# A change to a kernel

A Trainium2 kernel in raw Bass. Each change is traced through the code before it is run; then its result is given, and at the end why.

## The inputs

From the reference program:

~~~python
kernel_name = 'mk_cond_resid_d4_seqx_r4_1d0675'
~~~

The reference program's inputs, by name, type and shape:

~~~text
x: float32 [32, 256, 256]
cond_512: float32 [32, 128]
L0_cond_down_project: float32 [256, 64]
L0_cond_down_gamma: float32 [128, 64]
L0_cond_down_beta: float32 [128, 64]
L0_cond_up_project: float32 [64, 256]
L0_cond_up_gamma: float32 [128, 256]
L0_cond_up_beta: float32 [128, 256]
L1_cond_weight: float32 [256, 256]
L1_cond_bias: float32 [256]
L1_cond_affine_w: float32 [256, 128]
L1_cond_affine_b: float32 [256]
L2_cond_k_aff_w: float32 [256, 128]
L2_cond_k_aff_b: float32 [256]
L2_cond_k_w: float32 [256, 256]
L2_cond_k_b: float32 [256]
L2_cond_o_aff_w: float32 [256, 128]
L2_cond_o_aff_b: float32 [256]
L2_cond_o_w: float32 [256, 256]
L2_cond_o_b: float32 [256]
L3_cond_W_dec: float32 [128, 7710]
L3_cond_b_dec: float32 [7710]
L3_cond_V: float32 [30, 256]
~~~

## The kernel

This version passes the check below. Parts that the changes do not touch are left out, as marked.

~~~python
from contextlib import ExitStack
import numpy as np
import concourse.bass as bass
from concourse import mybir
F32 = mybir.dt.float32
ALU = mybir.AluOpType
ACT = mybir.ActivationFunctionType
AX = mybir.AxisListType
P = 128
C = 2
H, DH = 16, 16
G = 8
NG = 32
NQ = 4
NC = 4
CLAMP = 256.0
EPS = 1e-8
SETUP = 11392
UNROLL = 6
PA_STYLE1, PA_STYLEK, PA_DEMOD1, PA_N = 0, 2, 4, 6
PB_STYLEO, PB_DEMODO, PB_ULAST, PB_U = 0, 2, 4, 5
def build(nc, xT, condT, from_cond, w3T, columns, dproj, uproj, kb, wdec, bdec, bdec_last, vmat, ident, outT):
    B, _, _, S = xT.shape
    D = C * P
    HID = uproj.shape[0]
    K = vmat.shape[0]
    CD = condT.shape[0]
    GAIN = float(np.float32(1.0) / np.sqrt(CD).astype(np.float32))
    SCALE = 1.0 / float(np.sqrt(DH))
    KP = HID // 2 + 2
    PB_N = PB_U + C * K
    NROW = 2 * HID + 2 * D + D
    R_DG, R_DB, R_UG, R_UB, R_DK = 0, HID, 2 * HID, 2 * HID + D, 2 * HID + 2 * D
    W = C * S
    assert W == 512 and S == 2 * P and D == H * DH
    with ExitStack() as ctx:
        def sb(name, shape, dt=F32):
            return ctx.enter_context(nc.sbuf_tensor(name, shape, dt))
        def psum(name):
            return ctx.enter_context(nc.psum_tensor(name, [P, W], F32))
        def sem(name):
            return ctx.enter_context(nc.semaphore(name))
        rows_dram = nc.dram_tensor("rows_dram", [B, NROW], F32).ap()
        v_dram = nc.dram_tensor("v_dram", [2, P, W], F32).ap()
        cond = sb("cond", [CD, B])
# ... lines 46 to 51 left out
        bds, bdl = sb("bds", [P, C, K]), sb("bdl", [P, 1])
        vms = sb("vms", [P, D])
        idn = sb("idn", [P, P])
        pa_all, pb_all = sb("pa_all", [P, B, PA_N]), sb("pb_all", [P, B, PB_N])
        bc = sb("bc", [P, 2, NROW])
        pa, pb = sb("pa", [P, PA_N]), sb("pb", [P, 2, PB_N])
        wd, wu = sb("wd", [P, C, HID]), sb("wu", [HID, D])
        w1, wk, wo = sb("w1", [P, C, D]), sb("wk", [P, 2, C, D]), sb("wo", [P, 2, C, D])
        xin = sb("xin", [P, 2, W])
        hid = sb("hid", [HID, S])
# ... lines 62 to 73 left out
        x3 = sb("x3", [P, 2, W])
        rr = sb("rr", [P, S])
        at = (D + 1) * K
        wds = su[:, 0:at]
# ... lines 78 to 80 left out
        rows = su[0:B, at:at + NROW]
        at += NROW
        rk0, rk1 = su[0:B, at:at + D], su[0:B, at + D:at + 2 * D]
        at += 2 * D
        def setup_columns(at, n):
            return su[:, at:at + n * C * B].rearrange("p (n c b) -> p n c b", n=n, c=C)
        sty, sty2 = setup_columns(at, 3), setup_columns(at + 3 * C * B, 3)
        at += 6 * C * B
        dem, dt1, dt2 = (setup_columns(at + 2 * C * B * n, 2) for n in range(3))
        assert at + 6 * C * B <= SETUP
        gbd, gbu = fcs[:, 3 * D:3 * D + 2 * HID], fcs[:, 3 * D + 2 * HID:]
        ps_h, ps_f, ps_1, ps_k = (psum(n) for n in ("ps_h", "ps_f", "ps_1", "ps_k"))
        ps_o = ps_k
        ps_g = ctx.enter_context(nc.psum_tensor("ps_g", [P, 4, W], F32))
        ps_s, ps_t, ps_a, ps_l = (ps_g[:, n, :] for n in range(4))
        LOW, LOWP = slice(HID, HID + K), slice(HID, HID + KP)
        ld_cond, ld_w3, ld_small = sem("ld_cond"), sem("ld_w3"), sem("ld_small")
        ld_gamma, ld_wdec = sem("ld_gamma"), [sem("ld_wdec0"), sem("ld_wdec1")]
        bc0_ready, bc1_ready = sem("bc0_ready"), sem("bc1_ready")
        rows_out = sem("rows_out")
        x_in = [sem("x_in0"), sem("x_in1")]
        bc_in = [sem("bc_in0"), sem("bc_in1")]
        out_st = [sem("out_st0"), sem("out_st1")]
        bk_in, bv_in, v_out = ([sem(n + "0"), sem(n + "1")] for n in ("bk_in", "bv_in", "v_out"))
        zero_m, zero_k, zero_v = sem("zero_m"), sem("zero_k"), sem("zero_v")
        su_pe, su_act, su_dve = sem("su_pe"), sem("su_act"), sem("su_dve")
        dec_done, dec_turned, dec_out = sem("dec_done"), sem("dec_turned"), sem("dec_out")
        pa_ready, pb_ready, w1_ready, wo_ready = sem("pa_ready"), sem("pb_ready"), sem("w1_ready"), sem("wo_ready")
        pb0_ready = sem("pb0_ready")
        wd_half, wu_half, wk_half = sem("wd_half"), sem("wu_half"), sem("wk_half")
        wd_ready, wu_ready, wk_ready = sem("wd_ready"), sem("wu_ready"), sem("wk_ready")
        down_done, up_done, l1_done, key_done = sem("down_done"), sem("up_done"), sem("l1_done"), sem("key_done")
        hid_ready, x1_ready, y1_ready, yc_ready, x2_ready = (
            sem("hid_ready"), sem("x1_ready"), sem("y1_ready"), sem("yc_ready"), sem("x2_ready"))
        kx_ready, ct_ready, km_ready, vt_ready = sem("kx_ready"), sem("ct_ready"), sem("km_ready"), sem("vt_ready")
        s_done, max_ready, sd_ready, ex_ready = sem("s_done"), sem("max_ready"), sem("sd_ready"), sem("ex_ready")
        sum_ready, inv_ready, pr_ready = sem("sum_ready"), sem("inv_ready"), sem("pr_ready")
        pt_ready, am_ready = sem("pt_ready"), sem("am_ready")
        av_done, on_ready, t_done, ot_ready = sem("av_done"), sem("on_ready"), sem("t_done"), sem("ot_ready")
        o_done, z_ready, x3_ready = sem("o_done"), sem("z_ready"), sem("x3_ready")
        o_half, x2o_ready, x3_half = sem("o_half"), sem("x2o_ready"), sem("x3_half")
        l3_half, xo_half = sem("l3_half"), sem("xo_half")
        r_done, rr_ready, l3_done, xo_ready = sem("r_done"), sem("rr_ready"), sem("l3_done"), sem("xo_ready")
        def after(eng, s, b, per=1):
            if isinstance(b, int) and b < 0:
                return
            eng.wait_ge(s, (b + 1) * per if per > 1 else b + 1)
        def pair_count(b, par):
            return (b - par) * 8 + 16
        def quarters_count(b, slot):
            return (b - slot) * (8 * NQ) + 16 * NQ
        N_SMALL = 7
        SU_STY, SU_STY2, SU_VARK, SU_ROWS, SU_VAR1, SU_DEMOD1, SU_PAIR, SU_VARO, SU_DEMODO, SU_LAST = 1, 2, 3, 7, 8, 13, 16, 17, 22, 23
        SA_SQK, SA_SQ, SA_ROOTK, SA_ROWS, SA_STY, SA_PA0, SA_ROOT1, SA_ROOTO = 1, 2, 3, 4, 5, 6, 7, 8
        SP_STY, SP_BC0, SP_VARK, SP_ROWS, SP_VAR1, SP_BC1, SP_DK, SP_VARO, SP_LAST = 1, 2, 3, 4, 5, 6, 7, 8, 9
        FIRST, LAST = 8, 26
        assert (LAST - FIRST) % UNROLL == 0 and LAST + 5 < B
        def has(b):
            return not isinstance(b, int) or 0 <= b < B
        def steps(eng, step):
            for i in range(-4, FIRST):
                step(i, i % UNROLL)
            with eng.Fori(FIRST, LAST - UNROLL + 1, UNROLL) as i:
                for j in range(UNROLL):
                    step(i + j, (FIRST + j) % UNROLL)
            for i in range(LAST, B - 3):
                step(i, i % UNROLL)
        block = ctx.enter_context(nc.Block())
        @block.sync
        def _(sp):
            sp.dma_start(cond[:, :], condT).then_inc(ld_cond, 16)
            sp.dma_start(fcs[:, 0:3 * D], from_cond[:, 0:3 * D]).then_inc(ld_cond, 16)
            sp.dma_start(cols[:, :, :], columns).then_inc(ld_cond, 16)
            sp.dma_start(w3s[:, :, :, :], w3T).then_inc(ld_w3, 16)
            small = [(dpj[:, :, :], dproj), (upj[:, :], uproj), (kbr[:, :], kb.to_broadcast([P, D])),
                     (bds[:, :, :], bdec), (bdl[LOW, :], bdec_last), (vms[LOW, :], vmat), (idn[:, :], ident)]
            assert len(small) == N_SMALL
            sp.wait_ge(zero_m, 1)
            for dst, src in small:
                sp.dma_start(dst, src).then_inc(ld_small, 16)
            sp.dma_start(xin[:, 0, :], xT[0].rearrange("p c s -> p (c s)")).then_inc(x_in[0], 16)
            sp.dma_start(xin[:, 1, :], xT[1].rearrange("p c s -> p (c s)")).then_inc(x_in[1], 16)
            sp.wait_ge(su_act, SA_ROWS)
            sp.dma_start(rows_dram[:, 0:R_DK], rows[:, 0:R_DK]).then_inc(rows_out, 16)
            sp.wait_ge(su_dve, SU_ROWS)
            sp.dma_start(rows_dram[:, R_DK:], rows[:, R_DK:]).then_inc(rows_out, 16)
            sp.wait_ge(rows_out, 32)
            def load(b, par):
                after(sp, x1_ready, b - 2)
                sp.dma_start(xin[:, par, :], xT[b].rearrange("p c s -> p (c s)")).then_inc(x_in[par], 16)
                if b >= 4:
                    after(sp, wk_ready, b - 2)
                after(sp, wd_ready, b - 2)
                after(sp, wu_ready, b - 2)
                sp.dma_start(bc[:, par, :], rows_dram[b:b + 1, :].to_broadcast([P, NROW])).then_inc(bc_in[par], 16)
            load(2, 0)
            load(3, 1)
            def keys_to_diagonal(b, slot):
                after(sp, ct_ready, b)
                after(sp, s_done, b - 2)
                for q in range(1 if b == B - 1 else 2):
                    for a in range(2):
                        part = slice(64 * q + a, 64 * q + 64, 2)
                        sp.dma_start(bk[part, slot, 2 * q + a, :], ct[part, :]).then_inc(bk_in[slot], 16)
            def values_out(b, slot):
                after(sp, vt_ready, b)
                if b >= 2:
                    sp.wait_ge(bv_in[slot], quarters_count(b - 2, slot))
                sp.dma_start(v_dram[slot], vt[:, slot, :]).then_inc(v_out[slot], 16)
            def values_to_diagonal(b, slot):
                sp.wait_ge(v_out[slot], pair_count(b, slot))
                after(sp, av_done, b - 2)
                by_quadrant = v_dram[slot].rearrange("(q r) (c f) -> c r q f", q=NQ, c=NC)
                for c in range(NC):
                    sp.dma_start(bv[32 * c:32 * c + 32, slot, c, :].rearrange("r (q f) -> r q f", q=NQ), by_quadrant[c]).then_inc(bv_in[slot], 16)
# ... lines 196 to 209 left out
            for c in range(C):
                sp.wait_ge(*((xo_half, 1) if c == 0 else (xo_ready, B)))
                sp.dma_start(outT[B - 1][:, c, :], xo[(B - 1) % 2][:, c * S:(c + 1) * S]).then_inc(out_st[(B - 1) % 2], 16)
            sp.wait_ge(out_st[0], 16 * B // 2)
            sp.wait_ge(out_st[1], 16 * B // 2 + 16)
        @block.tensor
        def _(pe):
            pe.wait_ge(ld_cond, 16 * 3)
            for n in range(3):
                for c in range(C):
                    mm = pe.matmul(ps_h[:, (n * C + c) * B:(n * C + c + 1) * B], afs[n][:, c * P:(c + 1) * P],
                                   cond[:, :], start=True, stop=True, skip_group_check=True)
            mm.then_inc(su_pe, 1)
            first, second = (cond[:, b:b + 1].to_broadcast([CD, P]) for b in range(2))
            pe.wait_ge(ld_gamma, 16)
            pe.matmul(ps_f[:, 0:2 * HID], first, gbd, start=True, stop=True)
            pe.matmul(ps_1[:, :], first, gbu, start=True, stop=True).then_inc(su_pe, 1)
            pe.wait_ge(su_act, SA_SQK)
            pe.wait_ge(su_dve, SU_STY2)
            for c in range(C):
                mm = pe.matmul(ps_g[0:B, 0, 0:D], sty2[:, 1, c, :], x3[:, 0, c * D:(c + 1) * D],
                               start=(c == 0), stop=(c == C - 1))
            mm.then_inc(su_pe, 1)
            pe.matmul(ps_g[0:B, 1, 0:2 * HID], cond[:, :], gbd, start=True, stop=True)
            pe.matmul(ps_g[0:B, 2, :], cond[:, :], gbu, start=True, stop=True).then_inc(su_pe, 1)
            pe.wait_ge(su_act, SA_SQ)
            pe.wait_ge(ld_small, 16 * N_SMALL)
            def second_scales():
                pe.wait_ge(su_act, SA_ROWS)
                pe.matmul(ps_g[:, 2, 0:2 * HID], second, gbd, start=True, stop=True)
                pe.matmul(ps_l, second, gbu, start=True, stop=True).then_inc(su_pe, 1)
            def first_key_demodulations():
                pe.wait_ge(su_dve, SU_ROWS)
                for b in range(2):
                    mm = pe.matmul(ps_g[:, 0, b * D:(b + 1) * D], idn[0:B, b:b + 1].to_broadcast([B, P]), rows[:, R_DK:R_DK + D],
                                   start=True, stop=True)
                mm.then_inc(su_pe, 1)
            def variances(out, n, sq):
                for o in range(C):
                    for c in range(C):
                        mm = pe.matmul(out[:, o * B:(o + 1) * B], sq[:, c * D + o * P:c * D + (o + 1) * P], sty2[:, n, c, :],
                                       start=(c == 0), stop=(c == C - 1), skip_group_check=True)
                mm.then_inc(su_pe, 1)
            def decoder(c):
                pe.wait_ge(ld_wdec[c], 16 * 4)
                after(pe, dec_turned, c - 1)
                of_half = wds[:, c * P * K:(c + 1) * P * K].rearrange("p (q h n) -> p q h n", q=4, h=2)
                for h in range(2):
                    for q in range(4):
                        mm = pe.matmul(ps_g[32 * q:32 * q + 32, 2 + h, 0:16 * K], cond[:, :],
                                       of_half[:, q, h, :], start=True, stop=True, skip_group_check=True)
                mm.then_inc(dec_done, 1)
            def decoder_last():
                pe.matmul(ps_h[LOW, 0:B], wds[:, D * K:(D + 1) * K], cond[:, :], start=True, stop=True,
                          skip_group_check=True).then_inc(su_pe, 1)
            def last_row(b):
                return min(b, B - 1) if isinstance(b, int) else b
            def down_and_l3_in(b, par, b3, slot):
                if has(b):
                    after(pe, wd_ready, b)
                    pe.wait_ge(x_in[par], pair_count(b, par))
                    after(pe, hid_ready, b - 1)
                last = isinstance(b3, int) and b3 >= B - 2
                if has(b3):
                    after(pe, pb_ready, b3)
                    if last:
                        pe.wait_ge(x3_half, b3 - (B - 3))
                    else:
                        after(pe, x3_ready, b3)
                    after(pe, rr_ready, b3 - 1)
                for c in range(C):
                    if last and c == 1:
                        after(pe, x3_ready, b3)
                    if has(b):
                        for n in range(HID // 32):
                            mm = pe.matmul(ps_h[32 * n:32 * n + 32, 0:S], wd[:, c, 32 * n:32 * n + 32], xin[:, par, c * S:(c + 1) * S],
                                           start=(c == 0), stop=(c == C - 1), skip_group_check=True)
                        if c == C - 1:
                            mm.then_inc(down_done, 1)
                    if has(b3):
                        mm = pe.matmul(ps_h[LOW, 0:S], pb[:, slot, PB_U + c * K:PB_U + (c + 1) * K], x3[:, slot, c * S:(c + 1) * S],
                                       start=(c == 0), stop=(c == C - 1), skip_group_check=True)
                        if c == C - 1:
                            mm.then_inc(r_done, 1)
            def up_and_l3_out(b, b3):
                if has(b):
                    after(pe, wu_ready, b)
                    after(pe, hid_ready, b)
                    after(pe, x1_ready, b - 1)
                if has(b3):
                    after(pe, rr_ready, b3)
                    after(pe, xo_ready, b3 - 1)
                for c in range(C):
                    if has(b):
                        mm = pe.matmul(ps_f[:, c * S:(c + 1) * S], wu[:, c * P:(c + 1) * P], hid[:, :],
                                       start=True, stop=True, skip_group_check=True)
                        if c == C - 1:
                            mm.then_inc(up_done, 1)
                    if has(b3):
                        last = isinstance(b3, int) and b3 == B - 1
                        if last and c == 1:
                            after(pe, ot_ready, b3)
                        mm = pe.matmul((ps_t if last and c == 1 else ps_l)[:, c * S:(c + 1) * S], vms[LOWP, c * P:(c + 1) * P], rr[LOWP, :],
                                       start=True, stop=True, skip_group_check=True)
                        if c == C - 1:
                            mm.then_inc(l3_done, 1)
                        elif isinstance(b3, int) and b3 == B - 1:
                            mm.then_inc(l3_half, 1)
            def l1(b):
                after(pe, w1_ready, b)
                after(pe, x1_ready, b)
                after(pe, y1_ready, b - 1)
                for o in range(C):
                    for c in range(C):
                        mm = pe.matmul(ps_1[:, o * S:(o + 1) * S], w1[:, c, o * P:(o + 1) * P],
                                       x1[:, c * S:(c + 1) * S], start=(c == 0), stop=(c == C - 1),
                                       skip_group_check=True)
                mm.then_inc(l1_done, 1)
# ... lines 328 to 358 left out
            def turn(b):
                after(pe, on_ready, b)
                after(pe, ot_ready, b - 1)
                for c in range(C):
                    for a in range(2):
                        mm = pe.transpose(ps_t[:, c * S + a * P:c * S + (a + 1) * P], on[:, a * D + c * P:a * D + (c + 1) * P], idn[:, :])
                mm.then_inc(t_done, 1)
# ... lines 366 to 390 left out
            def fill(i, j):
                down_and_l3_in(i + 4, j % 2, i - 2, j % 2)
                if i == -4:
                    variances(ps_k, 0, x2[:, 0, :])
                if i == -3:
                    pe.wait_ge(bc1_ready, 2)
                    variances(ps_t, 2, x2[:, 1, :])
                if i == -2:
                    decoder(0)
                if has(i + 1):
                    scores(i + 1, (j + 1) % 2)
                up_and_l3_out(i + 4, i - 2)
                if has(i + 3):
                    key(i + 3, (j + 3) % UNROLL, (j + 1) % 2)
                if i == -4:
                    second_scales()
                l1(i + 4)
                if i == -4:
                    first_key_demodulations()
            def step(i, j):
                late = i >= B - 3
                if i == B:
                    out_proj(i - 1, (j + 1) % 2)
                if i == 2:
                    pe.wait_ge(su_dve, SU_LAST)
                if has(i + 4) or has(i - 2):
                    down_and_l3_in(i + 4, j % 2, i - 2, j % 2)
                if has(i + 1):
                    scores(i + 1, (j + 1) % 2)
                if late and i < B - 1:
                    out_proj(i - 1, (j + 1) % 2)
                if late and has(i):
                    attend(i, j % 2)
                if i == B - 1:
                    out_proj(i - 1, (j + 1) % 2)
                if has(i + 4) or has(i - 2):
                    up_and_l3_out(i + 4, i - 2)
                if not late:
                    attend(i, j % 2)
                if has(i + 3):
                    key(i + 3, (j + 3) % UNROLL, (j + 1) % 2)
                if has(i):
                    turn(i)
                if has(i + 4):
                    l1(i + 4)
                if i < B - 4:
                    out_proj(i, j % 2)
                if i == 0:
                    after(pe, on_ready, 0)
                    decoder(1)
                    decoder_last()
# ... lines 442 to 445 left out
            def l3_in(b):
                down_and_l3_in(B, 0, b, b % 2)
            def l3_out(b):
                up_and_l3_out(B, b)
# ... lines 450 to 472 left out
        def _(act):
            def load_decoder(c):
                ends = [c * P * K + n * 32 * K for n in range(4)] + [P * K if c == 0 else (D + 1) * K]
                for at, end in zip(ends, ends[1:]):
                    act.dma_start(wds[:, at:end], wdec[:, at:end]).then_inc(ld_wdec[c], 16)
# ... lines 478 to 487 left out
            act.activation(rk1[:, :], rk0[:, :], ACT.Sqrt).then_inc(su_act, 1)
            act.wait_ge(su_pe, SP_ROWS)
            act.copy(rows[:, 0:2 * HID], ps_g[0:B, 1, 0:2 * HID])
            act.copy(rows[:, R_UG:R_UG + 2 * D], ps_g[0:B, 2, :]).then_inc(su_act, 1)
            def put_styles():
                act.wait_ge(su_dve, SU_STY)
                act.copy(pa_all[:, :, PA_STYLE1:PA_STYLE1 + 2].rearrange("p b c -> p c b"), sty[:, 0, :, :])
                act.copy(pa_all[:, :, PA_STYLEK:PA_STYLEK + 2].rearrange("p b c -> p c b"), sty[:, 1, :, :])
                act.copy(pb_all[:, :, PB_STYLEO:PB_STYLEO + 2].rearrange("p b c -> p c b"), sty[:, 2, :, :]).then_inc(su_act, 1)
                act.wait_ge(su_act, SA_STY)
                act.copy(pa[:, 0:PA_DEMOD1], pa_all[:, 0, 0:PA_DEMOD1]).then_inc(su_act, 1)
            def put_demodulation():
                act.wait_ge(su_dve, SU_DEMOD1)
                act.copy(pa[:, PA_DEMOD1:], pa_all[:, 0, PA_DEMOD1:]).then_inc(pa_ready, 1)
            def root(n, su):
                act.wait_ge(su_dve, su)
                act.activation(dt1[:, n, :, :], dem[:, n, :, :], ACT.Sqrt).then_inc(su_act, 1)
            def store(b, par):
                after(act, xo_ready, b)
                act.dma_start(outT[bass.ds(b, 1), :, :, :].rearrange("o p c s -> p (o c s)"), xo[par]).then_inc(out_st[par], 16)
            def mask_keys(b):
                if isinstance(b, int) and b == 0:
                    act.wait_ge(su_dve, SU_PAIR)
                after(act, ct_ready, b)
                after(act, s_done, b - 1)
                for x in range(2):
                    ins = act.activation(km[:, :].rearrange("p (u x h) -> p x u h", x=2, h=H)[:, x], ct[:, :].rearrange("p (u h) -> p u h", h=H), ACT.Copy, scale=odd[:, x:x + 1])
                ins.then_inc(km_ready, 1)
            def put_parameters(b):
                after(act, wk_ready, b - 1)
                after(act, y1_ready, b - 1)
                if isinstance(b, int) and b == 0:
                    act.wait_ge(su_act, SA_PA0)
                else:
                    act.copy(pa[:, :], pa_all[:, bass.ds(b, 1), :].rearrange("p o n -> p (o n)")).then_inc(pa_ready, 1)
            def make_w1(b):
                if not isinstance(b, int) or b > 0:
                    after(act, pa_ready, b)
                after(act, l1_done, b - 1)
                for c in range(C):
                    ins = act.activation(w1[:, c, :], w1s[:, c, :], ACT.Copy, scale=pa[:, PA_STYLE1 + c:PA_STYLE1 + c + 1])
                ins.then_inc(w1_ready, 1)
            def first_wo():
                act.wait_ge(su_act, SA_STY)
                act.copy(pb[:, 0, 0:PB_DEMODO], pb_all[:, 0, 0:PB_DEMODO]).then_inc(pb0_ready, 1)
                act.wait_ge(pb0_ready, 1)
                scale_wo(0)
            def first_demodulation():
                act.wait_ge(su_dve, SU_DEMODO)
                act.copy(pb[:, 0, PB_DEMODO:PB_ULAST], pb_all[:, 0, PB_DEMODO:PB_ULAST]).then_inc(pb0_ready, 1)
                act.wait_ge(pb0_ready, 2)
            def first_decoder():
                act.wait_ge(dec_out, 2)
                act.wait_ge(su_dve, SU_LAST)
                act.copy(pb[:, 0, PB_ULAST:], pb_all[:, 0, PB_ULAST:]).then_inc(pb_ready, 1)
            def make_wo(b, par):
                after(act, r_done, b - 2)
                after(act, rr_ready, b - 2)
                act.copy(pb[:, par, :], pb_all[:, bass.ds(b, 1), :].rearrange("p o n -> p (o n)")).then_inc(pb_ready, 1)
                after(act, pb_ready, b)
                after(act, o_done, b - 2)
                scale_wo(par)
            def scale_wo(par):
                for c in range(C):
                    ins = act.activation(wo[:, par, c, :], wos[:, c, :], ACT.Copy, scale=pb[:, par, PB_STYLEO + c:PB_STYLEO + c + 1])
                ins.then_inc(wo_ready, 1)
            def relu(b):
                after(act, down_done, b)
                after(act, up_done, b - 1)
                act.activation(hid[:, :], ps_h[0:HID, 0:S], ACT.Relu).then_inc(hid_ready, 1)
            def y(b):
                after(act, l1_done, b)
                after(act, pa_ready, b)
                after(act, yc_ready, b - 1)
                for c in range(C):
                    ins = act.activation(y1[:, c * S:(c + 1) * S], ps_1[:, c * S:(c + 1) * S], ACT.Identity,
                                         scale=pa[:, PA_DEMOD1 + c:PA_DEMOD1 + c + 1], bias=b1s[:, c:c + 1])
                ins.then_inc(y1_ready, 1)
            def mask_probs(b):
                after(act, pt_ready, b)
                after(act, av_done, b - 1)
                for x in range(2):
                    ins = act.activation(am[:, :].rearrange("p (u x h) -> p x u h", x=2, h=H)[:, x], pt[:, :].rearrange("p (u h) -> p u h", h=H), ACT.Copy, scale=pair[:, x:x + 1])
                ins.then_inc(am_ready, 1)
            def exp(b):
                after(act, sd_ready, b)
                after(act, pr_ready, b - 1)
                after(act, sum_ready, b - 1)
                act.activation(ex, sc, ACT.Exp, scale=SCALE).then_inc(ex_ready, 1)
            def take_turned(b):
                after(act, t_done, b)
                if isinstance(b, int) and b == B - 1:
                    after(act, ex_ready, b)
                else:
                    after(act, o_done, b - 1)
                act.copy(sc if isinstance(b, int) and b == B - 1 else ot, ps_t).then_inc(ot_ready, 1)
            def z(b, par):
                after(act, o_done, b)
                after(act, x3_ready, b - 1)
                for c in range(C):
                    ins = act.activation(zz[:, c * S:(c + 1) * S], ps_o[:, c * S:(c + 1) * S], ACT.Identity,
                                         scale=pb[:, par, PB_DEMODO + c:PB_DEMODO + c + 1], bias=obs[:, c:c + 1])
                ins.then_inc(z_ready, 1)
            def r(b, par):
                after(act, r_done, b)
                after(act, l3_done, b - 1)
                if isinstance(b, int) and b == 0:
                    act.wait_ge(zero_m, 3)
                act.activation(rr[LOW, :], ps_h[LOW, 0:S], ACT.Identity, bias=pb[LOW, par, PB_ULAST:PB_ULAST + 1]).then_inc(rr_ready, 1)
            def fill(i, j):
                relu(i + 4)
                if i == -4:
                    put_styles()
                put_parameters(i + 4)
                make_w1(i + 4)
                if i == -3:
                    root(1, SU_VARO)
                if i == -4:
                    load_decoder(1)
                    root(0, SU_VAR1)
                    act.wait_ge(su_pe, SP_BC1)
                    act.copy(bc[:, 1, 0:2 * HID], ps_g[:, 2, 0:2 * HID]).then_inc(bc1_ready, 1)
                    act.copy(bc[:, 1, R_UG:R_UG + 2 * D], ps_l).then_inc(bc1_ready, 1)
                    put_demodulation()
                if has(i + 1):
                    exp(i + 1)
                    mask_keys(i + 2)
                y(i + 4)
                if i == -3:
                    mask_keys(0)
            def step(i, j):
                if isinstance(i, int) and i < 0:
                    fill(i, j)
                    return
                if isinstance(i, int) and i == 1:
                    first_demodulation()
                late = isinstance(i, int) and i >= B - 3
                if isinstance(i, int) and i == B:
                    z(i - 1, (j + 1) % 2)
                if has(i + 4):
                    put_parameters(i + 4)
                    relu(i + 4)
                if isinstance(i, int) and i == 0:
                    mask_probs(0)
                if has(i - 1) and not late:
                    z(i - 1, (j + 1) % 2)
                if has(i + 4):
                    make_w1(i + 4)
                if has(i + 1):
                    exp(i + 1)
                if late and i < B:
                    z(i - 1, (j + 1) % 2)
                if has(i + 2):
                    mask_keys(i + 2)
                if isinstance(i, int) and i == 0:
                    first_wo()
                if isinstance(i, int) and i == 1:
                    first_decoder()
                if has(i) and not (isinstance(i, int) and i == 0):
                    make_wo(i, j % 2)
                if has(i):
                    take_turned(i)
                if has(i - 2):
                    store(i - 2, j % 2)
                if has(i + 4):
                    y(i + 4)
                if has(i + 1):
                    mask_probs(i + 1)
# ... lines 656 to 686 left out
            def make_x2(b, slot):
                after(pool, yc_ready, b)
                after(pool, x1_ready, b)
                after(pool, x3_ready, b - UNROLL)
                after(pool, key_done, b - UNROLL)
                pool.tensor_tensor(x2[:, slot, :], x1[:, :], yc[:, :], ALU.add).then_inc(x2_ready, 1)
            def decoder_bias(c):
                pool.wait_ge(dec_turned, c + 1)
                pool.wait_ge(ld_small, 16 * N_SMALL)
                dst = pb_all[:, :, PB_U + c * K:PB_U + (c + 1) * K]
                pool.tensor_tensor(dst, dst, bds[:, c, :].unsqueeze(1).to_broadcast([P, B, K]), ALU.add).then_inc(dec_out, 1)
            def probs(b):
                after(pool, inv_ready, b)
                after(pool, ex_ready, b)
                after(pool, pt_ready, b - 1)
                pool.tensor_tensor(pr.rearrange("p (u j) -> p u j", j=H), ex.rearrange("p (u j) -> p u j", j=H),
                                   sinv[:, :].unsqueeze(2).to_broadcast([P, NG, H]), ALU.mult).then_inc(pr_ready, 1)
            def make_x3(b, slot, par):
                after(pool, z_ready, b)
                after(pool, x2_ready, b)
                after(pool, xo_ready, b - 2)
                pool.tensor_tensor(x3[:, par, :], x2[:, slot, :], zz, ALU.add).then_inc(x3_ready, 1)
# ... lines 709 to 731 left out
            def scale_up(b, par):
                row = bc[:, par, :]
                if isinstance(b, int) and b == 1:
                    pool.wait_ge(bc1_ready, 2)
                after(pool, up_done, b - 1)
                pool.tensor_tensor(wu[:, :], upj[:, :], row[0:HID, R_UG:R_UG + D], ALU.mult).then_inc(wu_half, 1)
                after(pool, wu_half, b)
                pool.tensor_tensor(wu[:, :], wu[:, :], row[0:HID, R_UB:R_UB + D], ALU.add).then_inc(wu_ready, 1)
            def fill(i, j):
                scale_down(i + 5, (j + 1) % 2)
                scale_up(i + 5, (j + 1) % 2)
                if has(i + 1):
                    probs(i + 1)
                make_x2(i + 4, (j + 4) % UNROLL)
                if i == -1:
                    decoder_bias(0)
            def step(i, j):
                if isinstance(i, int) and i < 0:
                    fill(i, j)
                    return
                if has(i + 3) and not (isinstance(i, int) and i == 0):
                    make_x2(i + 3, (j + 3) % UNROLL)
                if has(i + 4):
                    make_wk(i + 4, j % 2)
                if isinstance(i, int) and i == 1:
                    decoder_bias(1)
                if has(i + 5):
                    scale_down(i + 5, (j + 1) % 2)
                if has(i + 1):
                    probs(i + 1)
                if has(i - 1):
                    make_x3(i - 1, (j - 1) % UNROLL, (j + 1) % 2)
                if has(i + 5):
                    scale_up(i + 5, (j + 1) % 2)
# ... lines 766 to 776 left out
        def _(dve):
            count = [0]
            def setup(ins):
                count[0] += 1
                ins.then_inc(su_dve, 1)
                dve.wait_ge(su_dve, count[0])
            dve.wait_ge(su_pe, SP_STY)
            dve.wait_ge(ld_cond, 16 * 3)
            styles = ps_h[:, 0:3 * C * B].rearrange("p (n c b) -> p n c b", n=3, c=C)
# ... lines 786 to 794 left out
            def newton(var, root, tmp, out):
                yield dve.reciprocal(tmp, root)
                yield dve.tensor_tensor(root, tmp, tmp, ALU.mult)
                yield dve.scalar_tensor_tensor(out=root, in0=root, scalar=-0.5, in1=var, op0=ALU.mult, op1=ALU.mult)
                yield dve.scalar_tensor_tensor(out=out, in0=root, scalar=1.5, in1=tmp, op0=ALU.add, op1=ALU.mult)
            dve.wait_ge(su_pe, SP_VARK)
            setup(dve.tensor_scalar(rk0[:, :], ps_g[0:B, 0, 0:D], EPS, None, ALU.add))
            assert count[0] == SU_VARK
# ... lines 803 to 806 left out
            def variances(n, ps, made):
                dve.wait_ge(su_pe, made)
                setup(dve.tensor_scalar(dem[:, n, :, :].rearrange("p c b -> p (c b)"), ps[:, 0:C * B], EPS, None, ALU.add))
            def demodulation(n, root, dst):
                dve.wait_ge(su_act, root)
                var, first, tmp = (t[:, n, :, :].rearrange("p c b -> p (c b)") for t in (dem, dt1, dt2))
                for ins in newton(var, first, tmp, var):
                    setup(ins)
                setup(dve.tensor_copy(dst.rearrange("p b c -> p c b"), dem[:, n, :, :]))
            def first_demodulation():
                variances(0, ps_k, SP_VAR1)
                assert count[0] == SU_VAR1
                demodulation(0, SA_ROOT1, pa_all[:, :, PA_DEMOD1:PA_DEMOD1 + 2])
                assert count[0] == SU_DEMOD1
            def output_variances():
                variances(1, ps_t, SP_VARO)
                assert count[0] == SU_VARO
            def output_demodulation():
                demodulation(1, SA_ROOTO, pb_all[:, :, PB_DEMODO:PB_DEMODO + 2])
                assert count[0] == SU_DEMODO
            def rows_of_pairs():
                dve.wait_ge(ld_small, 16 * N_SMALL)
                setup(dve.tensor_reduce(pair[:, :], idn[:, :].rearrange("p (m x) -> p x m", x=2), AX.X, ALU.max))
                setup(dve.tensor_reduce(odd2[:, :, :], idn[:, :].rearrange("p (q x e) -> p x q e", q=2, x=2), AX.X, ALU.max))
                setup(dve.tensor_reduce(odd[:, :], odd2[:, :, :], AX.X, ALU.max))
                assert count[0] == SU_PAIR
            def decoder_last():
                dve.wait_ge(zero_m, 2)
                dve.wait_ge(ld_small, 16 * N_SMALL)
                dve.wait_ge(su_pe, SP_LAST)
                setup(dve.tensor_scalar(pb_all[LOW, :, PB_ULAST], ps_h[LOW, 0:B], bdl[LOW, 0:1], None, ALU.add))
                assert count[0] == SU_LAST
            def turn_decoder(c):
                dve.wait_ge(zero_m, 2)
                dve.wait_ge(dec_done, c + 1)
                at = PB_U + c * K
                dve.transpose(pb_all[:, :, at:at + K].rearrange("p b k -> p k b"),
                              ps_g[:, 2:4, 0:16 * K].rearrange("p h (f k) -> p k h f", k=K)).then_inc(dec_turned, 1)
            def make_wk(b, par):
                after(dve, pa_ready, b)
                after(dve, key_done, b - 2)
                if b < 2:
                    dve.wait_ge(su_pe, SP_DK)
                    demod = ps_g[:, 0, b * D:(b + 1) * D]
                else:
                    dve.wait_ge(bc_in[par], pair_count(b - 2, par))
                    demod = bc[:, par, R_DK:R_DK + D]
                for c in range(C):
                    ins = dve.scalar_tensor_tensor(out=wk[:, par, c, :], in0=wks[:, c, :], scalar=pa[:, PA_STYLEK + c:PA_STYLEK + c + 1],
                                                   in1=demod, op0=ALU.mult, op1=ALU.mult)
                ins.then_inc(wk_ready, 1)
            def make_x1(b, par):
                after(dve, up_done, b)
                after(dve, l1_done, b - 1)
                after(dve, x2_ready, b - 1)
                dve.scalar_tensor_tensor(out=x1[:, :], in0=xin[:, par, :], scalar=2.0, in1=ps_f[:, :],
                                         op0=ALU.mult, op1=ALU.add).then_inc(x1_ready, 1)
            def clip(b):
                after(dve, y1_ready, b)
                after(dve, x2_ready, b - 1)
                dve.tensor_scalar(yc[:, :], y1[:, :], -CLAMP, CLAMP, ALU.max, ALU.min).then_inc(yc_ready, 1)
            def take_keys(b):
                after(dve, key_done, b)
                after(dve, ct_ready, b - 1)
                after(dve, vt_ready, b - 1)
                dve.tensor_tensor(kx[:, :].rearrange("p (a f) -> p a f", a=2), ps_k[:, :].rearrange("p (a f) -> p a f", a=2),
                                  kbr[:, :].unsqueeze(1).to_broadcast([P, 2, D]), ALU.add).then_inc(kx_ready, 1)
            def turn_keys(b, slot):
                after(dve, kx_ready, b)
                after(dve, km_ready, b - 1)
                if not isinstance(b, int) or b >= 1:
                    dve.wait_ge(bk_in[1 - slot], quarters_count(b - 1, 1 - slot))
                dve.transpose(ct[:, :].rearrange("p (u h) -> p h u", h=H),
                              kx[:, :].rearrange("p (a h d) -> p h d a", a=2, h=H)).then_inc(ct_ready, 1)
            def turn_values(b, slot):
                after(dve, kx_ready, b)
                if not isinstance(b, int) or b >= 2:
                    dve.wait_ge(v_out[slot], pair_count(b - 2, slot))
                dve.transpose(vt[:, slot, :].rearrange("p (u d) -> p d u", d=DH),
                              kx[:, :].rearrange("p (a j d) -> p d j a", a=2, j=H)).then_inc(vt_ready, 1)
            def softmax_max(b):
                after(dve, s_done, b)
                dve.tensor_reduce(smax[:, :], ps_s.rearrange("p (u j) -> p u j", j=H), AX.X, ALU.max).then_inc(max_ready, 1)
            def softmax_shift(b):
                after(dve, max_ready, b)
                after(dve, ex_ready, b - 1)
                dve.tensor_tensor(sc.rearrange("p (u j) -> p u j", j=H), ps_s.rearrange("p (u j) -> p u j", j=H),
                                  smax[:, :].unsqueeze(2).to_broadcast([P, NG, H]), ALU.subtract).then_inc(sd_ready, 1)
            def softmax_sum(b):
                after(dve, ex_ready, b)
                dve.tensor_reduce(ssum[:, :], ex.rearrange("p (u j) -> p u j", j=H), AX.X, ALU.add).then_inc(sum_ready, 1)
            def softmax_inverse(b):
                after(dve, sum_ready, b)
                after(dve, pr_ready, b - 1)
                dve.reciprocal(sinv[:, :], ssum[:, :]).then_inc(inv_ready, 1)
            def turn_probs(b):
                after(dve, pr_ready, b)
                after(dve, am_ready, b - 1)
                dve.transpose(pt[:, :].rearrange("p (v e) -> p v e", e=2 * H),
                              pr.rearrange("p (v a j) -> p v j a", a=2, j=H)).then_inc(pt_ready, 1)
            def turn_attended(b):
                after(dve, av_done, b)
                after(dve, t_done, b - 1)
                dve.transpose(on.rearrange("p (r h d) -> p d r h", r=2, h=H),
                              ps_a.rearrange("p (m c d) -> p d c m", c=NC, d=DH)).then_inc(on_ready, 1)
            def r(b, par):
                after(dve, r_done, b)
                after(dve, pb_ready, b)
                after(dve, l3_done, b - 1)
                if isinstance(b, int) and b == 0:
                    dve.wait_ge(zero_m, 3)
                dve.tensor_scalar(rr[LOW, :], ps_h[LOW, 0:S], pb[LOW, par, PB_ULAST:PB_ULAST + 1], None, ALU.add).then_inc(rr_ready, 1)
            def make_out(b, par):
                after(dve, l3_done, b)
                after(dve, x3_ready, b)
                if not isinstance(b, int) or b >= 2:
                    dve.wait_ge(out_st[par], (b - par) * 8)
                dve.tensor_tensor(xo[par], x3[:, par, :], ps_l, ALU.add).then_inc(xo_ready, 1)
            def fill(i, j):
                if i == -2:
                    turn_decoder(0)
                if has(i + 1):
                    softmax_max(i + 1)
                    softmax_shift(i + 1)
                make_x1(i + 4, j % 2)
                if i == -4:
                    first_demodulation()
                if has(i + 1):
                    softmax_sum(i + 1)
                    softmax_inverse(i + 1)
                if has(i + 1):
                    turn_probs(i + 1)
                make_wk(i + 4, j % 2)
                if has(i + 3):
                    take_keys(i + 3)
                if i == -1:
                    clip(i + 4)
                if has(i + 3):
                    turn_keys(i + 3, (j + 1) % 2)
                if i == -3:
                    output_demodulation()
                if i < -1:
                    clip(i + 4)
                if i == -4:
                    rows_of_pairs()
                    output_variances()
                if has(i + 3):
                    turn_values(i + 3, (j + 1) % 2)
            def step(i, j):
                if isinstance(i, int) and i < 0:
                    fill(i, j)
                    return
                if has(i + 3) and not (isinstance(i, int) and i == 0):
                    clip(i + 3)
                if isinstance(i, int) and i == 1:
                    turn_decoder(1)
                    decoder_last()
                if has(i - 2):
                    r(i - 2, j % 2)
                if has(i + 1):
                    softmax_max(i + 1)
                    softmax_shift(i + 1)
                if has(i + 4):
                    make_x1(i + 4, j % 2)
                if has(i):
                    turn_attended(i)
                if has(i + 1):
                    softmax_sum(i + 1)
                    softmax_inverse(i + 1)
                if has(i + 3):
                    take_keys(i + 3)
                if has(i - 2):
                    make_out(i - 2, j % 2)
                if has(i + 1):
                    turn_probs(i + 1)
                if has(i + 3):
                    turn_keys(i + 3, (j + 1) % 2)
                    turn_values(i + 3, (j + 1) % 2)
# ... lines 985 to 1000 left out
            def add_bias(b, x2o):
                after(dve, x2_ready, B - 1)
                after(dve, vt_ready, B - 1)
                for c in range(C):
                    ins = dve.tensor_scalar(x2o[:, halves[c]], x2[:, b % UNROLL, halves[c]], obs[:, c:c + 1], None, ALU.add)
                ins.then_inc(x2o_ready, 1)
# ... lines 1007 to 1033 left out
def kernel(x, cond_512, L0_cond_down_project, L0_cond_down_gamma, L0_cond_down_beta, L0_cond_up_project,
# ... lines 1035 to 1041 left out
    B, S, D = x.shape
    K = L3_cond_V.shape[0]
    def chunks(w):
        w = _np.asarray(w)
        return w.reshape(D // 128, 128, -1).transpose(1, 0, 2)
    def column(v):
        return _np.asarray(v).reshape(D // 128, 128).T
# ... lines 1049 to 1069 left out
    args = [nc.dram_tensor(n, a.shape, _mybir.dt.from_np(a.dtype), kind="ExternalInput").ap() for n, a in arrays.items()]
    args.append(nc.dram_tensor("outT", arrays["xT"].shape, _mybir.dt.float32, kind="ExternalOutput").ap())
# ... lines 1072 to 1076 left out
~~~

## The check

Each version is built for the chip and then run in the instruction-level simulator with its race detector on. The run must end, and the outputs must be finite and agree with the reference within bounds. A version can fail by a data race, a semaphore race, a deadlock, NaN or inf, wrong values, a read of memory that it has not written, or a refusal by the build. The simulator fills memory that was never written with NaN and refuses most reads of bytes that still belong to an earlier tile.

## Change 1, to the kernel above

~~~diff
--- before.py
+++ after.py
@@ -94,6 +94,8 @@
         ps_g = ctx.enter_context(nc.psum_tensor("ps_g", [P, 4, W], F32))
         ps_s, ps_t, ps_a, ps_l = (ps_g[:, n, :] for n in range(4))
         LOW, LOWP = slice(HID, HID + K), slice(HID, HID + KP)
+        LAST_Q = slice(HID + 32, HID + 32 + K)
+        TOP, BOTTOM = slice(0, HID), slice(HID, P)
         ld_cond, ld_w3, ld_small = sem("ld_cond"), sem("ld_w3"), sem("ld_small")
         ld_gamma, ld_wdec = sem("ld_gamma"), [sem("ld_wdec0"), sem("ld_wdec1")]
         bc0_ready, bc1_ready = sem("bc0_ready"), sem("bc1_ready")
@@ -110,6 +112,7 @@
         wd_half, wu_half, wk_half = sem("wd_half"), sem("wu_half"), sem("wk_half")
         wd_ready, wu_ready, wk_ready = sem("wd_ready"), sem("wu_ready"), sem("wk_ready")
         down_done, up_done, l1_done, key_done = sem("down_done"), sem("up_done"), sem("l1_done"), sem("key_done")
+        hid_low = sem("hid_low")
         hid_ready, x1_ready, y1_ready, yc_ready, x2_ready = (
             sem("hid_ready"), sem("x1_ready"), sem("y1_ready"), sem("yc_ready"), sem("x2_ready"))
         kx_ready, ct_ready, km_ready, vt_ready = sem("kx_ready"), sem("ct_ready"), sem("km_ready"), sem("vt_ready")
@@ -129,7 +132,7 @@
             return (b - par) * 8 + 16
         def quarters_count(b, slot):
             return (b - slot) * (8 * NQ) + 16 * NQ
-        N_SMALL = 7
+        N_SMALL = 8
         SU_STY, SU_STY2, SU_VARK, SU_ROWS, SU_VAR1, SU_DEMOD1, SU_PAIR, SU_VARO, SU_DEMODO, SU_LAST = 1, 2, 3, 7, 8, 13, 16, 17, 22, 23
         SA_SQK, SA_SQ, SA_ROOTK, SA_ROWS, SA_STY, SA_PA0, SA_ROOT1, SA_ROOTO = 1, 2, 3, 4, 5, 6, 7, 8
         SP_STY, SP_BC0, SP_VARK, SP_ROWS, SP_VAR1, SP_BC1, SP_DK, SP_VARO, SP_LAST = 1, 2, 3, 4, 5, 6, 7, 8, 9
@@ -137,6 +140,10 @@
         assert (LAST - FIRST) % UNROLL == 0 and LAST + 5 < B
         def has(b):
             return not isinstance(b, int) or 0 <= b < B
+        def split(b):
+            if isinstance(b, int) and b < 6:
+                return S if b == 5 else P
+            return S - HID
         def steps(eng, step):
             for i in range(-4, FIRST):
                 step(i, i % UNROLL)
@@ -153,7 +160,7 @@
             sp.dma_start(cols[:, :, :], columns).then_inc(ld_cond, 16)
             sp.dma_start(w3s[:, :, :, :], w3T).then_inc(ld_w3, 16)
             small = [(dpj[:, :, :], dproj), (upj[:, :], uproj), (kbr[:, :], kb.to_broadcast([P, D])),
-                     (bds[:, :, :], bdec), (bdl[LOW, :], bdec_last), (vms[LOW, :], vmat), (idn[:, :], ident)]
+                     (bds[:, :, :], bdec), (bdl[LOW, :], bdec_last), (bdl[LAST_Q, :], bdec_last), (vms[LOW, :], vmat), (idn[:, :], ident)]
             assert len(small) == N_SMALL
             sp.wait_ge(zero_m, 1)
             for dst, src in small:
@@ -260,10 +267,25 @@
                                        of_half[:, q, h, :], start=True, stop=True, skip_group_check=True)
                 mm.then_inc(dec_done, 1)
             def decoder_last():
-                pe.matmul(ps_h[LOW, 0:B], wds[:, D * K:(D + 1) * K], cond[:, :], start=True, stop=True,
-                          skip_group_check=True).then_inc(su_pe, 1)
+                for rows in (LOW, LAST_Q):
+                    mm = pe.matmul(ps_h[rows, 0:B], wds[:, D * K:(D + 1) * K], cond[:, :], start=True, stop=True,
+                                   skip_group_check=True)
+                mm.then_inc(su_pe, 1)
             def last_row(b):
                 return min(b, B - 1) if isinstance(b, int) else b
+            def down_part(b, par, c, rows, tokens):
+                for n in range(HID // 32):
+                    mm = pe.matmul(ps_h[rows.start + 32 * n:rows.start + 32 * n + 32, tokens], wd[:, c, 32 * n:32 * n + 32],
+                                   xin[:, par, c * S + tokens.start:c * S + tokens.stop],
+                                   start=(c == 0), stop=(c == C - 1), skip_group_check=True)
+                return mm
+            def l3_part(b3, slot, c):
+                for n, rows in enumerate((LOW, LAST_Q)):
+                    mm = pe.matmul(ps_h[rows, 0:P], pb[:, slot, PB_U + c * K:PB_U + (c + 1) * K],
+                                   x3[:, slot, c * S + n * P:c * S + (n + 1) * P],
+                                   start=(c == 0), stop=(c == C - 1), skip_group_check=True)
+                if c == C - 1:
+                    mm.then_inc(r_done, 1)
             def down_and_l3_in(b, par, b3, slot):
                 if has(b):
                     after(pe, wd_ready, b)
@@ -277,28 +299,25 @@
                     else:
                         after(pe, x3_ready, b3)
                     after(pe, rr_ready, b3 - 1)
+                at = split(b)
+                if has(b):
+                    down_part(b, par, 0, TOP, slice(0, at))
                 for c in range(C):
                     if last and c == 1:
                         after(pe, x3_ready, b3)
-                    if has(b):
-                        for n in range(HID // 32):
-                            mm = pe.matmul(ps_h[32 * n:32 * n + 32, 0:S], wd[:, c, 32 * n:32 * n + 32], xin[:, par, c * S:(c + 1) * S],
-                                           start=(c == 0), stop=(c == C - 1), skip_group_check=True)
-                        if c == C - 1:
-                            mm.then_inc(down_done, 1)
                     if has(b3):
-                        mm = pe.matmul(ps_h[LOW, 0:S], pb[:, slot, PB_U + c * K:PB_U + (c + 1) * K], x3[:, slot, c * S:(c + 1) * S],
-                                       start=(c == 0), stop=(c == C - 1), skip_group_check=True)
-                        if c == C - 1:
-                            mm.then_inc(r_done, 1)
+                        l3_part(b3, slot, c)
+                if has(b):
+                    mm = down_part(b, par, 1, TOP, slice(0, at))
+                    if at < S:
+                        for c in range(C):
+                            mm = down_part(b, par, c, BOTTOM, slice(at, S))
+                    mm.then_inc(down_done, 1)
             def up_and_l3_out(b, b3):
                 if has(b):
                     after(pe, wu_ready, b)
                     after(pe, hid_ready, b)
                     after(pe, x1_ready, b - 1)
-                if has(b3):
-                    after(pe, rr_ready, b3)
-                    after(pe, xo_ready, b3 - 1)
                 for c in range(C):
                     if has(b):
                         mm = pe.matmul(ps_f[:, c * S:(c + 1) * S], wu[:, c * P:(c + 1) * P], hid[:, :],
@@ -307,6 +326,9 @@
                             mm.then_inc(up_done, 1)
                     if has(b3):
                         last = isinstance(b3, int) and b3 == B - 1
+                        if c == 0:
+                            after(pe, rr_ready, b3)
+                            after(pe, xo_ready, b3 - 1)
                         if last and c == 1:
                             after(pe, ot_ready, b3)
                         mm = pe.matmul((ps_t if last and c == 1 else ps_l)[:, c * S:(c + 1) * S], vms[LOWP, c * P:(c + 1) * P], rr[LOWP, :],
@@ -554,7 +576,10 @@
             def relu(b):
                 after(act, down_done, b)
                 after(act, up_done, b - 1)
-                act.activation(hid[:, :], ps_h[0:HID, 0:S], ACT.Relu).then_inc(hid_ready, 1)
+                at = split(b)
+                if at < S:
+                    act.activation(hid[:, at:S], ps_h[BOTTOM, at:S], ACT.Relu).then_inc(hid_low, 1)
+                act.activation(hid[:, 0:at], ps_h[TOP, 0:at], ACT.Relu).then_inc(hid_ready, 1)
             def y(b):
                 after(act, l1_done, b)
                 after(act, pa_ready, b)
@@ -593,7 +618,9 @@
                 after(act, l3_done, b - 1)
                 if isinstance(b, int) and b == 0:
                     act.wait_ge(zero_m, 3)
-                act.activation(rr[LOW, :], ps_h[LOW, 0:S], ACT.Identity, bias=pb[LOW, par, PB_ULAST:PB_ULAST + 1]).then_inc(rr_ready, 1)
+                for n, rows in enumerate((LOW, LAST_Q)):
+                    ins = act.activation(rr[LOW, n * P:(n + 1) * P], ps_h[rows, 0:P], ACT.Identity, bias=pb[rows, par, PB_ULAST:PB_ULAST + 1])
+                ins.then_inc(rr_ready, 1)
             def fill(i, j):
                 relu(i + 4)
                 if i == -4:
@@ -834,7 +861,9 @@
                 dve.wait_ge(zero_m, 2)
                 dve.wait_ge(ld_small, 16 * N_SMALL)
                 dve.wait_ge(su_pe, SP_LAST)
-                setup(dve.tensor_scalar(pb_all[LOW, :, PB_ULAST], ps_h[LOW, 0:B], bdl[LOW, 0:1], None, ALU.add))
+                for rows in (LOW, LAST_Q):
+                    ins = dve.tensor_scalar(pb_all[rows, :, PB_ULAST], ps_h[rows, 0:B], bdl[rows, 0:1], None, ALU.add)
+                setup(ins)
                 assert count[0] == SU_LAST
             def turn_decoder(c):
                 dve.wait_ge(zero_m, 2)
@@ -915,7 +944,11 @@
                 after(dve, l3_done, b - 1)
                 if isinstance(b, int) and b == 0:
                     dve.wait_ge(zero_m, 3)
-                dve.tensor_scalar(rr[LOW, :], ps_h[LOW, 0:S], pb[LOW, par, PB_ULAST:PB_ULAST + 1], None, ALU.add).then_inc(rr_ready, 1)
+                if has(b + 6):
+                    dve.wait_ge(hid_low, b + 6)
+                for n, rows in enumerate((LOW, LAST_Q)):
+                    ins = dve.tensor_scalar(rr[LOW, n * P:(n + 1) * P], ps_h[rows, 0:P], pb[rows, par, PB_ULAST:PB_ULAST + 1], None, ALU.add)
+                ins.then_inc(rr_ready, 1)
             def make_out(b, par):
                 after(dve, l3_done, b)
                 after(dve, x3_ready, b)
~~~

### Trace

1. The diff in order.
- New slices LAST_Q, TOP, BOTTOM.
- New semaphore hid_low.
- N_SMALL goes from 7 to 8, with a second load of bdec_last into bdl[LAST_Q].
- New split(b).
- PE decoder_last writes ps_h at LOW and LAST_Q.
- down_part and l3_part are new; down_and_l3_in is reordered.
- In up_and_l3_out, the waits on rr_ready and xo_ready move behind the first up matmul.
- ACT relu reads two pieces of ps_h.
- ACT r and DVE r read two row groups of ps_h; DVE r gains a wait on hid_low.
- DVE decoder_last writes PB_ULAST at both row groups.

2. Shapes. `hid[:, at:S]` gets `ps_h[BOTTOM, at:S]`, so P - HID must equal HID; `KP = HID // 2 + 2` and the 32-row loops fit HID = 64. Then LOW starts at 64, LAST_Q at 96, and BOTTOM is 64:128. The decoder writes `0:16 * K` of a 512-word bank, so K ≤ 32 and LAST_Q ends by 128. S = 256, so split gives 128 for b = 0..4, 256 for b = 5 and 192 afterwards, symbolic b included (loop trips have b ≥ 12). The turned view has 2 x 16 columns for B, and `LAST + 5 < B` asks for more than 31, so B = 32.

3. Are columns shared in quadrants 2 and 3? l3_part writes 0:128 at LOW and LAST_Q. BOTTOM takes 192:256, or 128:256 for b ≤ 4. These are disjoint. The matmuls of l3_part and BOTTOM name 32 rows at most, starting at 64 or 96, and contract 128 rows, so no two row tiles of theirs meet in ps_h.

4. Do the start flags damage an open group? Issue order for b = 6, b3 = 0: TOP c=0 (quadrants 0, 1), l3 c=0 at LOW and LAST_Q, l3 c=1 at both, TOP c=1, then BOTTOM c=0 and c=1. The Trainium skill's PSUM page says that a first matmul clears bits of the whole bank only in the quadrants it writes, and leaves data. TOP's group stays open while only quadrants 2 and 3 are cleared. BOTTOM c=0 clears 2 and 3 when l3 has already had its c=1 matmul. The l3 sums survive.

5. Do two engines meet in one quadrant of ps_h? r_done(0) fires before BOTTOM of b = 6 is written, so DVE r(0) could read quadrants 2 and 3 under PE writes, or beside ACT's BOTTOM read. The new `dve.wait_ge(hid_low, b + 6)` is the line to count. hid_low rises for b = 0..4 (5), not for b = 5, and for b = 6 reaches 6. After relu(n), n ≥ 6, it is n. r(0) waits for 6, meaning relu(6)'s lower read has finished, which itself followed down_done(6) on the last BOTTOM matmul. Middle: r(10) waits for 16 = relu(16). Last: r(25) waits for 31 = relu(31), and r(26) has no down(32) to fear and skips the wait. The count is exact. ACT's following TOP read is in quadrants 0 and 1, apart from DVE's.

6. Writes of the next trip: down(b) waits on hid_ready(b-1), raised by the second relu activation; ACT is strict FIFO by the Trainium skill, so the lower read is also finished. It waits on rr_ready(b3-1), raised by the second r instruction. At b3 = 26 there is no down, but rr_ready(25) stands behind hid_low 31. Closed.

7. Setup uses of ps_h. Styles fill columns 0:192 on all partitions. The printed PE wait for SU_STY2 = 2 precedes down(0), which overwrites columns 128:256 at BOTTOM; the DVE lines between the styles view and SU_STY2 are left out, but sty2 follows sty, and the TOP overwrite rests on the same wait. decoder_last at the end of step 0 writes quadrants 2 and 3: up(4) had waited for hid_ready(4), so relu(4)'s lower read is over. DVE reads them in step 1 while down(5) has at = 256 and touches only TOP. PE step 2 waits for SU_LAST before BOTTOM of b = 6. That is why b = 5 is exceptional.

8. Can the hid_low wait close a cycle? DVE step i, r(i-2), needs ACT relu(i+4) of step i. ACT has put_parameters before it, which needs wk_ready(i+3) and y1_ready(i+3), both of step i-1. relu needs down_done(i+4), whose PE waits are wd_ready(i+4), x_in, hid_ready(i+3), x3_ready(i-2), pb_ready(i-2), rr_ready(i-3): all from earlier steps. ACT's z, exp and make_wo, which need later DVE work, come behind relu. No cycle in the printed lines. In step 2, first_decoder had raised pb_ready(0) in ACT step 1, after SU_LAST from DVE step 1; closed.

9. The moved waits. `after(pe, rr_ready, b3)` and `after(pe, xo_ready, b3 - 1)` now sit at c == 0, before the first l3 matmul into ps_l. The up matmul ahead of them touches ps_f, hid and wu, guarded by x1_ready, hid_ready and wu_ready. c = 1 comes after both waits. For b3 = 31 the ot_ready wait still precedes ps_t. Nothing is lost.

10. First reads at LAST_Q. bdl[LAST_Q] is the sixth of the eight loads, and DVE waits for 16 * N_SMALL = 128. pb_all[LAST_Q, :, PB_ULAST] is written after zero_m 2, with the setup increment on the second instruction of the in-order engine; the total stays SU_LAST = 23. SP_LAST stays one increment. put via `pb_all[:, 0, PB_ULAST:]` after SU_LAST copies all partitions, and make_wo(1) follows. So the bias at rows 96 on is real.

11. Operand legality and indices. Each r piece has input and scalar starting at the same partition (64 or 96) and writes fp32 rr at 64; starts are multiples of 32, and each has one PSUM input. Tokens: `x3[:, slot, c * S + n * P...]` goes to `rr[LOW, n * P...]`, matching. xin uses c * S + tokens.start, and hid columns match. For b3 ≥ 30 the x3_ready wait stands before c = 1 of l3_part, so x3_half covers only c = 0.

12. Left-out lines of attend, key, out_proj, scores, make_wk, scale_down and last_x3 are not decided here; scale_down's wd overwrite would rest on down_done, which is now on the last reader of wd. The riskiest access is DVE r reading quadrants 2 and 3 of ps_h beside BOTTOM's write and relu's lower read; `dve.wait_ge(hid_low, b + 6)` closes it with exact counts. No fault was found, so the forecast is a pass.

Verdict before the run: it passes the check (chance of passing: 87 in 100).

### Result

The version passed the check.

## Why change 1 passed

A near version failed with a data race:

~~~text
PsumBankConflict: PSUM bank conflict (core 0): Activation READ(ps_h) and the earlier DVE READ(ps_h) both use PSUM bank 0, partitions 64-95, and nothing orders them: the earlier instruction is DVE instruction #84 and engine Activation is only synchronized with DVE instructions through #80.
[cut]
~~~

From that version to this one:

~~~diff
--- before.py
+++ after.py
@@ -113,4 +113,5 @@
         wd_ready, wu_ready, wk_ready = sem("wd_ready"), sem("wu_ready"), sem("wk_ready")
         down_done, up_done, l1_done, key_done = sem("down_done"), sem("up_done"), sem("l1_done"), sem("key_done")
+        hid_low = sem("hid_low")
         hid_ready, x1_ready, y1_ready, yc_ready, x2_ready = (
             sem("hid_ready"), sem("x1_ready"), sem("y1_ready"), sem("yc_ready"), sem("x2_ready"))
@@ -318,7 +319,4 @@
                     after(pe, hid_ready, b)
                     after(pe, x1_ready, b - 1)
-                if has(b3):
-                    after(pe, rr_ready, b3)
-                    after(pe, xo_ready, b3 - 1)
                 for c in range(C):
                     if has(b):
@@ -329,4 +327,7 @@
                     if has(b3):
                         last = isinstance(b3, int) and b3 == B - 1
+                        if c == 0:
+                            after(pe, rr_ready, b3)
+                            after(pe, xo_ready, b3 - 1)
                         if last and c == 1:
                             after(pe, ot_ready, b3)
@@ -577,8 +578,7 @@
                 after(act, up_done, b - 1)
                 at = split(b)
-                ins = act.activation(hid[:, 0:at], ps_h[TOP, 0:at], ACT.Relu)
                 if at < S:
-                    ins = act.activation(hid[:, at:S], ps_h[BOTTOM, at:S], ACT.Relu)
-                ins.then_inc(hid_ready, 1)
+                    act.activation(hid[:, at:S], ps_h[BOTTOM, at:S], ACT.Relu).then_inc(hid_low, 1)
+                act.activation(hid[:, 0:at], ps_h[TOP, 0:at], ACT.Relu).then_inc(hid_ready, 1)
             def y(b):
                 after(act, l1_done, b)
@@ -946,5 +946,5 @@
                     dve.wait_ge(zero_m, 3)
                 if has(b + 6):
-                    after(dve, down_done, b + 6)
+                    dve.wait_ge(hid_low, b + 6)
                 for n, rows in enumerate((LOW, LAST_Q)):
                     ins = dve.tensor_scalar(rr[LOW, n * P:(n + 1) * P], ps_h[rows, 0:P], pb[rows, par, PB_ULAST:PB_ULAST + 1], None, ALU.add)
~~~

The riskiest place is `ps_h`, partitions 64 to 127. After `r_done`, DVE `r(b)` reads LOW and LAST_Q there, while PE goes on to write BOTTOM for b + 6 and ACT `relu(b + 6)` reads it. Different columns do not help: the Trainium skill's PSUM page counts two engines in one bank and 32-partition quadrant as a collision, reads against reads included.

`dve.wait_ge(hid_low, b + 6)` keeps them apart. `hid_low` rises on the BOTTOM read for b = 0 to 4, skips b = 5 where `split` gives S, and stands at b + 6 once `relu(b + 6)` has read its lower part. That read itself follows `down_done`, so PE's BOTTOM write is finished too. The other piece of `relu` reads TOP, quadrants 0 and 1.

The near version waited with `after(dve, down_done, b + 6)`. That orders DVE behind PE only, and the same increment releases ACT. Its message names this pair of readers, ACT and DVE, in bank 0 at partitions 64-95. The likely instructions are `relu`'s BOTTOM read and `r`'s LOW read. The wait on the new semaphore is the cure; with the increments split, the TOP piece comes last so that `hid_ready` still covers both pieces.

On a chip. No chip run of this version is shown, and a pass in the simulator leaves that open.

The trace in hindsight. The forecast was right. Step 5 decided it, with the correct counts: 6 for r(0), 16 for r(10), 31 for r(25), and no wait from r(26).

Step 8's list of PE waits holds: `x3_ready(i-2)`, for one, is raised in step i - 1. One detail there is wrong: exp and make_wo need DVE work of step i, but z(i-1) waits for `o_done(i-1)` and `x3_ready(i-2)`, which by the printed order belong to step i - 1. The conclusion is not affected, since relu stands before all three wherever `r` waits on `hid_low`.

The result settles the doubt over a cycle through `hid_low`. Step 7's styles order and step 12's `scale_down` rested on left-out lines; step 2 inferred HID = 64 and B = 32.

To carry over. When a change puts two engines' data into different columns of one PSUM bank and quadrant, check that the wait of one reader names the other reader's completion, not merely the matmul that released both, and recount the semaphore where some trips skip its increment.
